# A change to a kernel

A Trainium2 kernel in raw Bass. Each change is traced through the code before it is run; then its result is given, and at the end why.

## The inputs

From the reference program:

~~~python
kernel_name = 'mk_decoder_preln_d4_seqx_r8_040d6f'
~~~

The reference program's inputs, by name, type and shape:

~~~text
x: float32 [8, 128, 128]
ctx_1024: float32 [8, 128, 128]
mask_BxS2_bf1: bool [8, 128]
L0_attn_ln_w: float32 [128]
L0_attn_ln_b: float32 [128]
L0_attn_W_in: float32 [128, 512]
L0_attn_conv_w: float32 [256, 1, 4]
L0_attn_conv_b: float32 [256]
L0_attn_W_xproj: float32 [256, 136]
L0_attn_W_dt: float32 [8, 256]
L0_attn_b_dt: float32 [256]
L0_attn_A_log: float32 [256, 64]
L0_attn_D: float32 [256]
L0_attn_W_out: float32 [256, 128]
L0_xattn_W_q: float32 [128, 128]
L0_xattn_W_kv: float32 [128, 256]
L0_xattn_W_c: float32 [128, 128]
L0_ffn_gate_weight: float32 [8, 128]
L0_ffn_w_gate: float32 [8, 64, 128]
L0_ffn_w_up: float32 [8, 64, 128]
L0_ffn_w_down: float32 [8, 128, 64]
L0_ffn_ws_gate: float32 [128, 128]
L0_ffn_ws_up: float32 [128, 128]
L0_ffn_ws_down: float32 [128, 128]
L1_attn_qkv_w: float32 [384, 128]
L1_attn_qkv_b: float32 [384]
L1_attn_proj_w: float32 [128, 128]
L1_attn_proj_b: float32 [128]
L1_attn_rel_pos_emb: float32 [255, 128]
L1_xattn_W: float32 [128, 256]
L1_xattn_b: float32 [128]
L1_ffn_Wg: float32 [128, 16]
L1_ffn_bg: float32 [16]
L1_ffn_bias: float32 [16]
L1_ffn_W1: float32 [16, 128, 256]
L1_ffn_b1: float32 [16, 256]
L1_ffn_W2: float32 [16, 256, 128]
L1_ffn_b2: float32 [16, 128]
L2_attn_wq: float32 [128, 128]
L2_attn_wk: float32 [128, 32]
L2_attn_wv: float32 [128, 32]
L2_attn_wo: float32 [128, 128]
L2_xattn_w_sim: float32 [384]
L2_xattn_b_sim: float32 [1]
L2_xattn_W_qv: float32 [512, 128]
L2_xattn_b_qv: float32 [128]
L2_ffn_ln1_w: float32 [128]
L2_ffn_ln1_b: float32 [128]
L2_ffn_ln2_w: float32 [128]
L2_ffn_ln2_b: float32 [128]
L2_ffn_Wqkv: float32 [128, 384]
L2_ffn_bqkv: float32 [384]
L2_ffn_Wo: float32 [128, 128]
L2_ffn_bo: float32 [128]
L2_ffn_gate_W: float32 [128, 8]
L2_ffn_fc1_w: float32 [8, 512, 128]
L2_ffn_fc1_b: float32 [8, 512]
L2_ffn_fc2_w: float32 [8, 128, 512]
L2_ffn_fc2_b: float32 [8, 128]
L3_attn_W_attn: float32 [128, 256]
L3_attn_b_attn: float32 [256]
L3_attn_W_k2: float32 [128, 128]
L3_attn_b_k2: float32 [128]
L3_attn_W_proj: float32 [128, 128]
L3_attn_b_proj: float32 [128]
L3_xattn_Wq: float32 [128, 128]
L3_xattn_bq: float32 [128]
L3_xattn_Wk: float32 [128, 128]
L3_xattn_bk: float32 [128]
L3_xattn_Wv: float32 [128, 128]
L3_xattn_bv: float32 [128]
L3_xattn_Wo: float32 [128, 128]
L3_xattn_bo: float32 [128]
L3_ffn_shared_up: float32 [512, 128]
L3_ffn_shared_gate: float32 [512, 128]
L3_ffn_shared_down: float32 [128, 512]
L3_ffn_routed_up: float32 [7, 512, 128]
L3_ffn_routed_gate: float32 [7, 512, 128]
L3_ffn_routed_down: float32 [7, 128, 512]
L3_ffn_router_w: float32 [7, 128]
~~~

## The kernel

This version passes the check below. Parts that the changes do not touch are left out, as marked.

~~~python
from contextlib import ExitStack
import numpy as np
import concourse.bass as bass
from concourse import mybir
F32 = mybir.dt.float32
BF16 = mybir.dt.bfloat16
U8 = mybir.dt.uint8
U32 = mybir.dt.uint32
ACT = mybir.ActivationFunctionType
ALU = mybir.AluOpType
AX = mybir.AxisListType
B, S, D = 8, 128, 128
T = B * S
HALF = 512
H, DH = 16, 8
HG = 4
NG = H // HG
# ... lines 18 to 20 left out
INNER, STATE, RANK, TAPS = 256, 64, 8, 4
IC = INNER // 128
FREQ = S // 2 + 1
class Steps:
    def __init__(self, sem):
        self.sem, self.n, self.i, self.k = sem, 0, None, 0
    def inc(self, instruction):
        instruction.then_inc(self.sem, 1)
        if self.i is None:
            self.n += 1
            return self.n
        self.k += 1
        return self.i * self.per + (self.n + self.k)
    def done(self, engine, instruction):
        engine.wait_ge(self.sem, self.inc(instruction))
# ... lines 36 to 41 left out
class Ring:
    def __init__(self, sem, depth, spare=0):
        self.sem, self.depth, self.spare = sem, depth, spare
        self.start = depth + spare
    def ended(self, n):
        return n + (self.start + 1)
    def free(self, n):
        return n + (self.spare + 1)
def layout(name_shapes):
    table, at = {}, 0
# ... lines 52 to 79 left out
ROWS_AT, ROWS_N = layout(ROWS)
class Model:
    def __init__(self, nc, ctx, dram):
        self.nc, self.dram = nc, dram
        self.n_norm = self.n_attn = self.n_tail = self.n_moe = self.n_route = 0
        def sb(name, shape, dt=F32):
            return ctx.enter_context(nc.sbuf_tensor(name, shape, dt))
        def sem(name):
            return ctx.enter_context(nc.semaphore(name))
        self.X = sb("X", [S, B, D])
        self.XN = sb("XN", [S, B, D])
        self.XNT = sb("XNT", [D, T])
# ... lines 92 to 111 left out
        self.dve_steps, self.pool_steps = Steps(sem("dve_steps")), Steps(sem("pool_steps"))
# ... lines 113 to 120 left out
        self.weighed = Ring(sem("weighed"), 2)
        self.out_done = Ring(sem("out_done"), 2)
        self.proj, self.evac = sem("proj"), sem("evac")
        self.n_proj = self.n_evac = self.n_values = 0
        self.value_done = sem("value_done")
        self.w_loaded = [sem(f"w_loaded{e}") for e in range(2)]
        self.up_done = Ring(sem("up_done"), 2)
        self.act_done = Ring(sem("act_done"), 2)
# ... lines 129 to 135 stand in the diff
        self.sem = sem
    def w(self, name, rows=slice(0, 128)):
        for table, pack in ((MAMBA_AT, self.mamba_pack), (SMALL_AT, self.small_pack)):
            if name in table:
                at, n = table[name]
                return pack[rows, at:at + n]
        raise KeyError(name)
    def row(self, name):
        at, n = ROWS_AT[name]
        return self.row_pack[:, at:at + n]
def bcast_mid(ap, n):
    return ap.unsqueeze(1).to_broadcast([ap.shape[0], n, ap.shape[1]])
def bcast_last(ap, n):
    return ap.unsqueeze(2).to_broadcast([ap.shape[0], ap.shape[1], n])
def start_stage(nc, m):
    d = m.dram
    with nc.Block() as block:
        @block.sync
        def _(sp):
            sp.dma_start(m.X[:], d["x"]).then_inc(m.loaded_x, 16)
            sp.dma_start(m.mamba_pack[:], d["mamba"]).then_inc(m.loaded_mamba, 16)
            sp.dma_start(m.small_pack[:], d["small"]).then_inc(m.loaded_rest, 16)
            sp.dma_start(m.row_pack[:], d["rows"].to_broadcast([128, ROWS_N])).then_inc(m.loaded_rest, 16)
# ... lines 159 to 163 left out
        def _(pool):
            for ring in m.rings["pool"]:
                pool.sem_inc(ring.sem, ring.start)
            nc.gpsimd.memset(m.neghalf[:], -0.5)
        @block.tensor
        def _(pe):
            for ring in m.rings["tensor"]:
                pe.sem_inc(ring.sem, ring.start)
        @block.scalar
        def _(act):
            for ring in m.rings["scalar"]:
                act.sem_inc(ring.sem, ring.start)
        @block.vector
        def _(dve):
            for ring in m.rings["vector"]:
                dve.sem_inc(ring.sem, ring.start)
            dve.wait_ge(m.loaded_x, 16)
            dve.wait_ge(m.loaded_mamba, 16)
            nc.vector.tensor_copy(m.identb[:], m.w("ident"))
            nc.vector.tensor_tensor(m.select2[:], m.w("ident")[:, 0:STATE], m.w("ident")[:, STATE:], ALU.add)
def norm_stage(nc, m, src, dst, weight=None, bias=None):
    with ExitStack() as ctx:
        norm = Norm(nc, m, ctx, src, dst, weight, bias)
        norm.emit(ctx.enter_context(nc.Block()))
class Norm:
    def __init__(self, nc, m, ctx, src, dst, weight=None, bias=None):
        n = m.n_norm
        m.n_norm += 1
        self.nc, self.m, self.n, self.src, self.dst, self.weight, self.bias = nc, m, n, src, dst, weight, bias
        self.stats = ctx.enter_context(nc.sbuf_tensor(f"stats{n}", [S, B, 6], F32))
        self.mv = ctx.enter_context(nc.sbuf_tensor(f"mv{n}", [S, B, 2], F32))
        self.ve = ctx.enter_context(nc.sbuf_tensor(f"ve{n}", [S, B], F32))
        self.rstd = ctx.enter_context(nc.sbuf_tensor(f"rstd{n}", [S, B], F32))
        self.ps = ctx.enter_context(nc.psum_tensor(f"norm_ps{n}", [D, T], F32))
    def emit(self, block, ready=(None, None)):
        nc, m, n, src, dst, ps = self.nc, self.m, self.n, self.src, self.dst, self.ps
        stats, mv, ve, rstd, weight, bias = self.stats, self.mv, self.ve, self.rstd, self.weight, self.bias
# ... lines 201 to 234 left out
        def _(pool):
            for half in range(2):
                bs = slice(half * HB, (half + 1) * HB)
                pool.wait_ge(m.stats_ready, 2 * n + half + 1)
                nc.gpsimd.tensor_tensor(rstd[:, bs], ve[:, bs], m.neghalf[:, bs], ALU.pow).then_inc(m.rstd_ready, 1)
        @block.tensor
        def _(pe):
            for b in range(B):
                pe.wait_ge(m.normed, n * B + b + 1)
                t = nc.tensor.transpose(ps[:, b * S:(b + 1) * S], dst[:, b, :], m.w("ident"))
                if b % 4 == 3:
                    t.then_inc(m.turned, 1)
        @block.scalar
        def _(act):
            act.wait_ge(m.turned, 2 * n + 2)
            copy_turned(nc.scalar, 1)
def project(nc, m, jobs):
    with ExitStack() as ctx:
        ps = [ctx.enter_context(nc.psum_tensor(f"proj_ps{m.n_proj}_{i}", [128, HALF], F32)) for i in range(4)]
        block = ctx.enter_context(nc.Block())
        base_p, base_e = m.n_proj, m.n_evac
        units = [(j, half) for j in range(len(jobs)) for half in range(T // HALF)]
        m.n_proj += len(units)
        m.n_evac += len(units)
        cols = lambda half: slice(half * HALF, (half + 1) * HALF)
        @block.tensor
        def _(pe):
            for u, (j, half) in enumerate(units):
                weights, sources = jobs[j][1:3]
# ... lines 264 to 270 left out
        def _(act):
            for u, (j, half) in enumerate(units):
                out, weights, sources, bias, func = (*jobs[j], None)[:5]
# ... lines 274 to 286 left out
    units = [(j, half) for j in range(len(parts)) for half in range(2)]
    with ExitStack() as ctx:
        ps = [[ctx.enter_context(nc.psum_tensor(f"in_ps{call}_{i}_{k}", [128, HALF], F32))
               for k in range(2 if turn else 1)] for i in range(slots)]
# ... lines 291 to 294 left out
        block = ctx.enter_context(nc.Block())
        base_p, base_e, base_v = m.n_proj, m.n_evac, m.n_values
# ... lines 297 to 299 left out
        cols = lambda half: slice(half * HALF, (half + 1) * HALF)
# ... lines 301 to 343 left out
        def _(pool):
            nc.gpsimd.memset(V[:, :, :, DH:DH + 1], 1.0)
            if turn:
                for u, (j, half) in enumerate(units):
                    pool.wait_ge(m.evac, base_e + u + 1)
                    out = parts[j][0][:, cols(half)].rearrange("p (b s) -> p b s", b=B // 2)
                    nc.gpsimd.tensor_tensor(out, out, swapped[u][:], ALU.add)
# ... lines 351 to 364 left out
    U0, B0 = call * B * NG, call * B
    scale = float(DH) ** -0.5
    with ExitStack() as ctx:
        sb = lambda name, shape, dt=F32: ctx.enter_context(nc.sbuf_tensor(f"{name}_a{call}", shape, dt))
# ... lines 369 to 377 left out
        block = ctx.enter_context(nc.Block())
        ident = m.w("ident")
# ... lines 380 to 497 left out
def out_project(nc, m, O, weight, bias_row=None, bias_times=1.0, target=None, norm=None):
    Y = m.X if target is None else target
# ... lines 500 to 503 left out
        ps = ctx.enter_context(nc.psum_tensor(f"tail_t{n}", [D, T], F32))
        py = ctx.enter_context(nc.psum_tensor(f"tail_y{n}", [S, B, D], F32))
        norm = Norm(nc, m, ctx, *(norm or (m.X, m.XN)))
        block = ctx.enter_context(nc.Block())
        ready = []
        base_p, base_e = m.n_proj, m.n_evac
# ... lines 510 to 515 left out
                t = nc.tensor.transpose(ps[:, b * S:(b + 1) * S], O[:, b, :], m.w("ident"))
# ... lines 517 to 525 left out
        def _(act):
            for half in range(2):
                act.wait_ge(m.proj, base_p + half + 1)
                nc.scalar.activation(OT[:, halves[half]], ps[:, halves[half]], ACT.Copy).then_inc(m.evac, 1)
# ... lines 530 to 540 left out
class EarlyWork:
    def __init__(self, nc, m, ctx):
        self.nc, self.m = nc, m
        self.table = ctx.enter_context(nc.sbuf_tensor("table", [128, 2, H], F32))
        self.tableT = ctx.enter_context(nc.sbuf_tensor("tableT", [H, 2 * S], F32))
        self.mask = m.O[:].rearrange("p b d -> p (b d)")
        self.ps = ctx.enter_context(nc.psum_tensor("table_ps", [H, 2 * S], F32))
    def emit(self, block):
        nc, m, table, tableT, mask, ps = self.nc, self.m, self.table, self.tableT, self.mask, self.ps
# ... lines 550 to 554 left out
        def _(sp):
            sp.wait_ge(copied, 1)
            sp.dma_start(tab, tableT[:]).then_inc(stored, 16)
            sp.wait_ge(stored, 16)
            sp.dma_start(m.pos_bias[:], bass.AP(tab.tensor, tab.offset, [[1, S], [2 * S, H], [1, S]])
                         ).then_inc(m.bias_loaded, 16)
        @block.vector
        def _(dve):
            m.dve_steps.inc(nc.vector.memset(m.q_mask[:], 0.0))
            m.dve_steps.done(dve, nc.vector.memset(m.k_mask[:], 0.0))
            nc.vector.memset(m.q_mask[32:33, :], 1.0)
            nc.vector.memset(m.k_mask[32:33, :], -BIG).then_inc(cleared, 1)
            dve.wait_ge(m.loaded_rest, 96)
            nc.vector.tensor_reduce(table[:], m.rel[:].rearrange("p c (h d) -> p c h d", h=H), AX.X,
                                    ALU.add).then_inc(summed, 1)
        @block.tensor
        def _(pe):
            pe.wait_ge(summed, 1)
            for c in range(2):
                t = nc.tensor.transpose(ps[:, c * 128:(c + 1) * 128], table[:, c, :], m.w("ident"))
            t.then_inc(turned, 1)
# ... lines 576 to 586 left out
        def _(pool):
            pool.wait_ge(widened, 1)
            view = mask.rearrange("p (b s) -> p b s", b=B)
            for out, name in ((m.masked_cos, "rope0c"), (m.masked_sin, "rope0s")):
                nc.gpsimd.tensor_tensor(out[:], view, bcast_mid(m.w(name), B), ALU.mult)
def add_products(nc, m, terms, extra=None, bias_row=None, norm=True, early=False):
    with ExitStack() as ctx:
        py = ctx.enter_context(nc.psum_tensor(f"sum_y{m.n_proj}", [S, B, D], F32))
        norm = Norm(nc, m, ctx, m.X, m.XN) if norm else None
        early = EarlyWork(nc, m, ctx) if early else None
        block = ctx.enter_context(nc.Block())
        ready = []
# ... lines 599 to 603 left out
        def _(pe):
            for b in range(B):
                for k, (source, w) in enumerate(terms):
                    t = nc.tensor.matmul(py[:, b, :], source(b), w, start=(k == 0), stop=(k == len(terms) - 1))
                if b % 4 == 3:
                    t.then_inc(m.proj, 1)
# ... lines 610 to 626 left out
        sb = lambda name, shape, dt=F32: outer.enter_context(nc.sbuf_tensor(name, shape, dt))
# ... lines 628 to 643 left out
                def _(pool):
                    for c in range(IC):
                        nc.gpsimd.memset(padded[c][:, :, 0:TAPS - 1], 0.0)
# ... lines 647 to 669 left out
                def _(act):
                    act.wait_ge(m.dve_steps.sem, v_conv)
                    nc.scalar.activation(u[:], conv[:], ACT.Silu)
# ... lines 673 to 682 left out
            def _(dve):
                for c in range(IC):
                    v = m.dve_steps.inc(nc.vector.scalar_tensor_tensor(
                        out=y[:, c, :], in0=u[:, c, :], scalar=m.w("Dskip")[:, c:c + 1], in1=y[:, c, :],
                        op0=ALU.mult, op1=ALU.add))
                dve.wait_ge(m.dve_steps.sem, v)
                nc.vector.tensor_tensor(y[:], y[:], gate[:], ALU.mult)
        W_out = m.w("W_out").rearrange("p (c n) -> p c n", c=IC)
        add_products(nc, m, [((lambda b, c=c: y[:, c, b * S:(b + 1) * S]), W_out[:, c, :]) for c in range(IC)],
                     extra=m.XN[:], early=True)
# ... lines 693 to 745 left out
        def _(pool):
            for k, (rows, high) in enumerate(((is_b, BC[0]), (is_c, BC[1]))):
                pool.wait_ge(high_ready, k + 1)
                nc.gpsimd.tensor_tensor(rest[rows, :], BCf[rows, :], high[rows, :], ALU.subtract).then_inc(rest_ready, 1)
            pool.wait_ge(mid_ready, 1)
            nc.gpsimd.tensor_tensor(BC[2][:], rest[:], mid[:], ALU.subtract)
def scan_block(nc, m, outer, delta, du, A, BC, y):
    sb = lambda name, shape, dt=F32: outer.enter_context(nc.sbuf_tensor(name, shape, dt))
# ... lines 754 to 761 left out
    Y = [ps_ctx.enter_context(nc.psum_tensor(f"Y{c}", [128, T], F32)) for c in range(IC)]
# ... lines 763 to 779 left out
        def _(pe):
            for ring in (spread_b, spread_c):
                pe.sem_inc(ring.sem, ring.start)
        @block.scalar
        def _(act):
            for ring in (c_copied, decayed):
                act.sem_inc(ring.sem, ring.start)
        @block.vector
        def _(dve):
            for ring in (fed, scanned):
                dve.sem_inc(ring.sem, ring.start)
            dve.sem_inc(first_summed, 1)
    with nc.Block() as block:
        @block.tensor
        def _(pe):
            def spread(out, n, c):
# ... lines 796 to 803 left out
                    t = nc.tensor.matmul(Y[c][:, halves[half]], m.w("ident"), hC[c][p][:, halves[half]],
                                         start=start, stop=stop, skip_group_check=True)
# ... lines 806 to 826 left out
        def _(act):
            with act.Fori(0, STATE // PASS) as i:
                for k in range(PASS):
                    n, p = i * PASS + k, k % 2
                    for c in range(IC):
# ... lines 832 to 836 left out
                        if c == 0:
                            act.wait_ge(spread_c.sem, spread_c.ended(n))
                            act.wait_ge(weighed.sem, i * (2 * PASS) + (2 * k + 2))
                            nc.scalar.activation(Cs[p][:], Cp[:], ACT.Copy).then_inc(c_copied.sem, 1)
        @block.vector
        def _(dve):
            with dve.Fori(0, STATE // PASS) as i:
                for k in range(PASS):
                    n, p = i * PASS + k, k % 2
                    dve.wait_ge(spread_b.sem, spread_b.ended(n))
                    for c in range(IC):
                        use = i * (2 * PASS) + (2 * k + c)
                        dve.wait_ge(scanned.sem, scanned.ended(use) - 2)
                        nc.vector.tensor_tensor(inp[c][:], du[:, c, :], Bp[:], ALU.mult).then_inc(fed.sem, 1)
                    for c in range(IC):
                        use = i * (2 * PASS) + (2 * k + c)
                        dve.wait_ge(fed.sem, fed.ended(use))
                        dve.wait_ge(decayed.sem, decayed.ended(use))
# ... lines 855 to 864 left out
            nc.vector.tensor_tensor(y[:, 0, :], y[:, 0, :], Y[0][:], ALU.add)
            nc.vector.tensor_copy(y[:, 1, :], Y[1][:])
        @block.gpsimd
        def _(pool):
            with pool.Fori(0, STATE // PASS) as i:
                for k in range(PASS):
                    n, p = i * PASS + k, k % 2
                    pool.wait_ge(c_copied.sem, c_copied.ended(n))
                    for c in range(IC):
                        use = i * (2 * PASS) + (2 * k + c)
                        pool.wait_ge(scanned.sem, scanned.ended(use))
                        if c == 1:
                            pool.wait_ge(summed1, n + 1)
                        elif k == 2:
                            pool.wait_ge(first_summed, i + 2)
                        else:
# ... lines 881 to 908 stand in the diff
                steps.done(dve, nc.vector.memset(val[:], -1.0))
# ... lines 910 to 927 stand in the diff
            steps.done(dve, nc.vector.tensor_copy(indexf[:], index[:, :, 0:2]))
            if kind in ("sigmoid", "softmax_all"):
                eps, times = (1e-20, 2.5) if kind == "sigmoid" else (1e-9, 1.0)
                steps.done(dve, nc.vector.scalar_tensor_tensor(out=tmp[:], in0=best[:, :, 0], scalar=eps,
                                                               in1=best[:, :, 1], op0=ALU.add, op1=ALU.add))
                steps.done(dve, nc.vector.reciprocal(tmp[:], tmp[:]))
                for k in range(2):
# ... lines 935 to 942 stand in the diff
            for k in range(2):
                out = comb if k == 0 else eq[:]
                steps.done(dve, nc.vector.tensor_tensor(out, bcast_mid(m.w("iota16")[:, 0:EP], B),
# ... lines 946 to 971 stand in the diff
                t = nc.scalar.activation(val[:, :, 0:E], val[:, :, 0:E], ACT.Exp)
# ... lines 973 to 980 stand in the diff
    m.n_hunit += 2 * E * FC if gated else 0
    call = m.n_moe
    m.n_moe += 1
    F = FC * 128
# ... lines 985 to 990 stand in the diff
        G = [ctx.enter_context(nc.psum_tensor(f"G{call}_{i}", [128, HALF], F32)) for i in range(2)]
        U = [ctx.enter_context(nc.psum_tensor(f"U{call}_{i}", [128, HALF], F32)) for i in range(2)] if gated else G
# ... lines 993 to 998 stand in the diff
        def _(sp):
            with sp.Fori(0, E // 2) as i:
                for e in range(2):
                    sp.wait_ge(m.y_done.sem, i * 4 + m.y_done.ended(S0 + 2 * e - 3))
                    sp.dma_start(W[e][:], weights[bass.ds(i * 2 + e, 1)].squeeze(0)).then_inc(m.w_loaded[e], 16)
        @block.tensor
        def _(pe):
            with pe.Fori(0, E // 2) as i:
                def up(s):
                    e, half = s // 2, s % 2
                    if half == 0:
                        pe.wait_ge(m.w_loaded[e], i * 16 + 16 * (E0 // 2 + 1))
                    for fc in range(FC):
                        u = unit(i, s, fc)
                        pe.wait_ge(m.act_done.sem, m.act_done.free(u + U0))
                        at = slice(fc * 128, (fc + 1) * 128)
                        cols = slice(half * HALF, (half + 1) * HALF)
                        t = nc.tensor.matmul(G[fc % 2][:], W[e][:, at], m.XNT[:, cols], start=True, stop=True)
                        if gated:
                            pe.wait_ge(m.h_done.sem, m.h_done.free(u + H0))
                            at = slice(F + fc * 128, F + (fc + 1) * 128)
                            t = nc.tensor.matmul(U[fc % 2][:], W[e][:, at], m.XNT[:, cols], start=True, stop=True)
                        t.then_inc(m.up_done.sem, 1)
                def to_down(s):
                    e = s // 2
                    last = unit(i, s, FC - 1)
                    if gated:
                        pe.wait_ge(m.h_done.sem, m.h_done.ended(last + H0))
                    else:
                        pe.wait_ge(m.act_done.sem, m.act_done.ended(last + U0))
                    pe.wait_ge(m.added.sem, m.added.free(i * 16 + (4 * (S0 + s) + 3)))
# ... lines 1030 to 1038 left out
        def _(act):
            with act.Fori(0, E // 2) as i:
                for s in range(4):
                    for fc in range(FC):
                        u = unit(i, s, fc)
                        act.wait_ge(m.up_done.sem, m.up_done.ended(u + U0))
                        if gated:
                            act.wait_ge(m.h_done.sem, m.h_done.free(u + H0))
                            t = nc.scalar.activation(silu[fc % 2][:], G[fc % 2][:], func)
                        else:
                            if fc == 0:
                                act.wait_ge(m.y_done.sem, m.y_done.free(i * 4 + (S0 + s)))
                            t = nc.scalar.activation(hid[s % 2][:, fc, :], G[fc % 2][:], func,
                                                     bias=W[s // 2][:, down + F + fc:down + F + fc + 1])
                        t.then_inc(m.act_done.sem, 1)
        @block.vector
        def _(dve):
            with dve.Fori(0, E // 2) as i:
                def gate(s):
                    for fc in range(FC):
                        u = unit(i, s, fc)
                        if fc == 0:
                            dve.wait_ge(m.y_done.sem, m.y_done.free(i * 4 + (S0 + s)))
                        dve.wait_ge(m.act_done.sem, m.act_done.ended(u + U0))
                        nc.vector.tensor_tensor(hid[s % 2][:, fc, :], silu[fc % 2][:], U[fc % 2][:],
                                                ALU.mult).then_inc(m.h_done.sem, 1)
                def add(s):
                    n = i * 16 + 4 * (S0 + s)
                    dve.wait_ge(m.y_done.sem, m.y_done.ended(i * 4 + (S0 + s)))
# ... lines 1068 to 1114 stand in the diff
        QT, KT = sb("QT", [D, T]), sb("KT", [D, T])
        V = sb("V", [S, B, H, DH + 1])
        four = lambda a: (lambda half: a[:, half * (B // 2):(half + 1) * (B // 2), :])
        attention_inputs(nc, m, [(QT, m.XNT, m.w("L0x_q"), m.w("L0x_qs")), (KT, m.CT, m.w("L0x_k"), m.w("L0x_ks"))],
                         V, m.CT, m.w("L0x_v"), turn=(four(m.masked_cos), four(m.masked_sin)))
        attend(nc, m, QT, KT, V, m.O, token_masks=(m.q_mask, m.k_mask))
    out_project(nc, m, m.O, m.w("L0x_o"))
def attention1(nc, m):
    with ExitStack() as ctx:
        sb = lambda name, shape, dt=F32: ctx.enter_context(nc.sbuf_tensor(f"{name}_a1", shape, dt))
        QT, KT = sb("QT", [D, T]), sb("KT", [D, T])
        V = sb("V", [S, B, H, DH + 1])
        BN = HALF // S
        bias = sb("bias", [S, H, S])
        ps_ctx = ExitStack()
        ps = [ps_ctx.enter_context(nc.psum_tensor(f"bias_ps{g}", [S, HALF], F32)) for g in range(NG)]
        base = m.n_proj
        m.n_proj += NG
        with nc.Block() as block:
            @block.vector
            def _(dve):
                dve.wait_ge(m.bias_loaded, 16)
                nc.vector.scalar_tensor_tensor(out=m.pos_bias[:], in0=m.pos_bias[:], scalar=float(DH) ** 0.5,
                                               in1=bcast_mid(m.w("causal_flip"), H), op0=ALU.mult,
                                               op1=ALU.add).then_inc(m.bias_scaled, 1)
            @block.tensor
            def _(pe):
                pe.wait_ge(m.bias_scaled, 1)
                for g in range(NG):
                    nc.tensor.matmul(ps[g][:], m.w("flip"), m.pos_bias[:, g * BN:(g + 1) * BN, :], start=True,
                                     stop=True).then_inc(m.proj, 1)
            @block.scalar
            def _(act):
                for g in range(NG):
                    act.wait_ge(m.proj, base + g + 1)
                    nc.scalar.activation(bias[:, g * BN:(g + 1) * BN, :], ps[g][:].rearrange("p (h k) -> p h k", h=BN),
                                         ACT.Copy)
# ... lines 1152 to 1161 left out
            def _(dve):
                m.dve_steps.done(dve, nc.vector.tensor_reduce(
                    mean[:], m.CT[:].rearrange("p (b s) -> p b s", b=B), AX.X, ALU.add))
                nc.vector.tensor_scalar(mean[:], mean[:], 1.0 / S, None, ALU.mult)
# ... lines 1166 to 1168 left out
def ffn1_stage(nc, m):
    expert_stage(nc, m, "L1f", 16, 2, "softmax_two", ACT.Relu, m.dram["L1f_w"],
                 rows=(m.row("L1f_bg"), m.row("L1f_bias")), b2=m.w("L1f_b2", slice(0, 16)))
def attention2(nc, m):
    with ExitStack() as ctx:
        sb = lambda name, shape, dt=F32: ctx.enter_context(nc.sbuf_tensor(f"{name}_a2", shape, dt))
# ... lines 1175 to 1181 left out
def bidirectional2(nc, m):
    with ExitStack() as outer:
        sb = lambda name, shape, dt=F32: outer.enter_context(nc.sbuf_tensor(f"{name}_x2", shape, dt))
        hw, P, PTs = sb("hw", [D, T]), sb("P", [S, B, S]), sb("PTs", [S, T])
        F2, F3, F4 = (sb(name, [D, T]) for name in ("F2", "F3", "F4"))
        top, total, best = sb("top", [S, B]), sb("total", [S, B]), sb("best", [S, B])
        batt, btop, btotal = sb("batt", [B, S]), sb("btop", [B, 1]), sb("btotal", [B, 1])
        battT, hc = sb("battT", [S, B]), sb("hc", [D, B])
        steps = m.dve_steps
        halves = [slice(0, HALF), slice(HALF, T)]
        with ExitStack() as ctx:
            sim = ctx.enter_context(nc.psum_tensor("sim", [S, B, S], F32))
            small = ctx.enter_context(nc.psum_tensor("small_x2", [S, 256], F32))
            base_p, base_e = m.n_proj, m.n_evac
# ... lines 1196 to 1207 left out
                    v["best"] = steps.inc(nc.vector.tensor_scalar(best[:], best[:], m.row("L2x_bsim"), None, ALU.add))
# ... lines 1209 to 1229 left out
                    pe.wait_ge(steps.sem, v["best"])
                    nc.tensor.transpose(small[0:B, 128:256], best[:], m.w("ident")).then_inc(m.proj, 2)
                @block.scalar
                def _(act):
                    act.wait_ge(steps.sem, v["shift"])
                    nc.scalar.activation(P[:], P[:], ACT.Exp).then_inc(m.evac, 1)
                    act.wait_ge(steps.sem, v["bshift"])
                    nc.scalar.activation(batt[:], batt[:], ACT.Exp).then_inc(m.evac, 1)
        with ExitStack() as ctx:
# ... lines 1239 to 1241 left out
            base_p, base_e = m.n_proj, m.n_evac
# ... lines 1243 to 1247 left out
                    nc.tensor.transpose(small[:, 0:B], batt[:], m.w("ident", slice(0, B))[:, 0:B]).then_inc(m.proj, 1)
                    for b in range(B):
                        t = nc.tensor.transpose(pt[:, b * S:(b + 1) * S], P[:, b, :], m.w("ident"))
# ... lines 1251 to 1285 left out
        add_products(nc, m, [((lambda b, f=f: f[:, b * S:(b + 1) * S]), w[:, k * D:(k + 1) * D])
                             for k, f in enumerate((m.XNT, F2, F3, F4))], bias_row=m.row("L2x_b"))
# ... lines 1288 to 1290 left out
        sb = lambda name, shape, dt=F32: ctx.enter_context(nc.sbuf_tensor(f"{name}_b2", shape, dt))
# ... lines 1292 to 1300 left out
        def _(dve):
            nc.vector.tensor_tensor(m.X[:], m.X[:], m.XN[:], ALU.add)
# ... lines 1303 to 1306 left out
        sb = lambda name, shape, dt=F32: ctx.enter_context(nc.sbuf_tensor(f"{name}_a3", shape, dt))
# ... lines 1308 to 1318 left out
                def _(pe):
                    for b in range(B):
                        t = nc.tensor.transpose(later[0:S - 1, b, :], m.XNT[:, b * S + 1:(b + 1) * S], m.w("ident"))
                    t.then_inc(m.proj, 1)
                @block.vector
                def _(dve):
                    dve.wait_ge(m.proj, base + 1)
                    v4 = lambda a: a.rearrange("p b (h d) -> p b h d", h=H)
                    for b in range(B):
                        heads = lambda a: a[0:S - 1, b, :].rearrange("p (h d) -> p h d", h=H)
                        nc.vector.tensor_tensor(V[0:S - 1, b, :, 0:DH], heads(later), heads(m.O), ALU.subtract)
# ... lines 1330 to 1332 left out
            def _(dve):
                nc.vector.scalar_tensor_tensor(out=m.O[:], in0=O2[:], scalar=m.w("row1"), in1=m.O[:], op0=ALU.mult,
                                               op1=ALU.add)
    out_project(nc, m, m.O, m.w("L3a_o"), m.row("L3a_bo"), bias_times=2.0)
def autocorrelation3(nc, m):
    steps = m.dve_steps
    TOP = 4
    with ExitStack() as outer:
        sb = lambda name, shape, dt=F32: outer.enter_context(nc.sbuf_tensor(f"{name}_x3", shape, dt))
# ... lines 1342 to 1344 left out
        re, im, tmp = sb("re", [FREQ, T]), sb("im", [FREQ, T]), sb("tmp", [FREQ, T])
        res, ims = sb("res", [FREQ, B * H]), sb("ims", [FREQ, B * H])
        corr, best, index = sb("corr", [128, S]), sb("best", [128, 8]), sb("index", [128, 8], U32)
        indexf, wt, one = sb("indexf", [128, TOP]), sb("wt", [128, TOP]), sb("one", [128, 1])
# ... lines 1349 to 1358 left out
        base_p, base_e = m.n_proj, m.n_evac
# ... lines 1360 to 1412 left out
                nc.tensor.transpose(pw[:, 0:128], wvec[:], m.w("ident")).then_inc(m.proj, 1)
# ... lines 1414 to 1417 left out
            def _(act):
                act.wait_ge(steps.sem, v["shift"])
                nc.scalar.activation(wt[:], wt[:], ACT.Exp).then_inc(m.evac, 2)
# ... lines 1421 to 1427 left out
        ps = ctx.enter_context(nc.psum_tensor(f"lin_ps{m.n_proj}", [S, B, D], F32))
        block = ctx.enter_context(nc.Block())
# ... lines 1430 to 1432 left out
        def _(pe):
            for b in range(B):
                t = nc.tensor.matmul(ps[:, b, :], source[:, b * S:(b + 1) * S], weight, start=True, stop=True)
                if b % 4 == 3:
                    t.then_inc(m.proj, 1)
        @block.vector
        def _(dve):
            for half in range(2):
                dve.wait_ge(m.proj, base + half + 1)
                bs = slice(4 * half, 4 * half + 4)
                nc.vector.tensor_tensor(out[:, bs, :], ps[:, bs, :], bcast_mid(bias_row, B // 2), ALU.add)
# ... lines 1444 to 1454 left out
            def _(sp):
                if stages < 3:
                    sp.wait_ge(m.bias_loaded, 16)
                sp.dma_start(dram["out"], m.X[:]).then_inc(m.stored, 16)
                sp.wait_ge(m.stored, 16)
# ... lines 1460 to 1462 left out
def pack(table, total, arrays, rows=128):
    out = np.zeros((rows, total), np.float32)
    for name, (at, n) in table.items():
# ... lines 1466 to 1559 left out
    gate, up, down = (np.concatenate([i[f"L3_ffn_routed_{n}"], i[f"L3_ffn_shared_{n}"][None]]).transpose(0, 2, 1)
                      for n in ("gate", "up", "down"))
    out["L3f_w"] = np.concatenate([gate, up, by_chunks(down)], axis=2)
    return {k: np.ascontiguousarray(v) for k, v in out.items()}
def kernel(**inputs):
# ... lines 1565 to 1578 left out
    dram = {name: nc.dram_tensor(name, list(v.shape), mybir.dt.from_np(v.dtype), kind="ExternalInput").ap()
            for name, v in arrays.items()}
    dram["rel_table"] = nc.dram_tensor("rel_table", [H, 2 * S], F32, kind="Internal").ap()
    dram["out"] = nc.dram_tensor("out", [S, B, D], F32, kind="ExternalOutput").ap()
# ... lines 1583 to 1585 left out
~~~

## The check

Each version is built for the chip and then run in the instruction-level simulator with its race detector on. The run must end, and the outputs must be finite and agree with the reference within bounds. A version can fail by a data race, a semaphore race, a deadlock, NaN or inf, wrong values, a read of memory that it has not written, or a refusal by the build. The simulator fills memory that was never written with NaN and refuses most reads of bytes that still belong to an earlier tile.

## Change 1, to the kernel above

~~~diff
--- before.py
+++ after.py
@@ -129,7 +129,9 @@
         self.h_done = Ring(sem("h_done"), 2)
         self.y_done = Ring(sem("y_done"), 2, spare=1)
         self.added = Ring(sem("added"), 8)
-        self.n_expert = self.n_unit = self.n_hunit = 0
+        self.n_expert = self.n_unit = self.n_hunit = self.n_b2 = 0
+        self.logits_done, self.route_exped = sem("logits_done"), sem("route_exped")
+        self.comb_turned, self.comb_copied, self.b2_done = sem("comb_turned"), sem("comb_copied"), sem("b2_done")
         self.rings = {"pool": [self.kq], "tensor": [self.scored, self.p_turned, self.weighed, self.up_done, self.y_done],
                       "vector": [self.shifted, self.out_done, self.h_done, self.added],
                       "scalar": [self.exped, self.pt_copied, self.act_done]}
@@ -881,28 +883,28 @@
                             pool.wait_ge(others_summed, i * (PASS - 1) + (k + 1 - k // 2))
                         nc.gpsimd.tensor_tensor(hC[c][p][:], h[c][p][:], Cs[p][:], ALU.mult).then_inc(weighed.sem, 1)
     ps_ctx.close()
-def route(nc, m, E, weight, kind, comb, combT=None, rows=()):
-    n = m.n_route
-    m.n_route += 1
-    EP = 16 if E > 8 else 8
-    with ExitStack() as ctx:
+class Route:
+    def __init__(self, nc, m, ctx, E, weight, kind, comb, rows=()):
+        self.nc, self.m, self.E, self.weight, self.kind, self.comb, self.rows = nc, m, E, weight, kind, comb, rows
+        self.n = n = m.n_route
+        m.n_route += 1
+        self.EP = EP = 16 if E > 8 else 8
         sb = lambda name, shape, dt=F32: ctx.enter_context(nc.sbuf_tensor(f"{name}_r{n}", shape, dt))
-        val, eq = sb("val", [S, B, EP]), sb("eq", [S, B, EP])
-        best, index = sb("best", [S, B, 8]), sb("index", [S, B, 8], U32)
-        indexf, wt, tmp = sb("indexf", [S, B, 2]), sb("wt", [S, B, 2]), sb("tmp", [S, B])
-        ps = ctx.enter_context(nc.psum_tensor(f"logits{n}", [S, B, EP], F32))
-        psT = ctx.enter_context(nc.psum_tensor(f"combT_ps{n}", [16, T], F32))
-        block = ctx.enter_context(nc.Block())
-        base_p, base_e = m.n_proj, m.n_evac
-        m.n_proj += 1 if combT is None else 3
-        m.n_evac += 4
+        self.val, self.eq = sb("val", [S, B, EP]), sb("eq", [S, B, EP])
+        self.best, self.index = sb("best", [S, B, 8]), sb("index", [S, B, 8], U32)
+        self.indexf, self.wt, self.tmp = sb("indexf", [S, B, 2]), sb("wt", [S, B, 2]), sb("tmp", [S, B])
+        self.ps = ctx.enter_context(nc.psum_tensor(f"logits{n}", [S, B, EP], F32))
+    def emit(self, block):
+        nc, m, n, E, EP, kind, comb = self.nc, self.m, self.n, self.E, self.EP, self.kind, self.comb
+        val, eq, best, index, indexf = self.val, self.eq, self.best, self.index, self.indexf
+        wt, tmp, ps = self.wt, self.tmp, self.ps
         v = {}
         @block.vector
         def _(dve):
             steps = m.dve_steps
-            dve.wait_ge(m.proj, base_p + 1)
+            dve.wait_ge(m.logits_done, n + 1)
             if kind == "sigmoid":
-                dve.wait_ge(m.evac, base_e + 1)
+                dve.wait_ge(m.route_exped, n + 1)
                 steps.done(dve, nc.vector.tensor_scalar(val[:], val[:], 1.0, None, ALU.add))
                 steps.done(dve, nc.vector.reciprocal(val[:], val[:]))
             elif kind == "softmax_all":
@@ -910,18 +912,20 @@
                 steps.done(dve, nc.vector.tensor_reduce(tmp[:], ps[:, :, 0:E], AX.X, ALU.max))
                 v["shifted"] = steps.inc(nc.vector.tensor_tensor(val[:, :, 0:E], ps[:, :, 0:E], bcast_last(tmp[:], E),
                                                                  ALU.subtract))
-                dve.wait_ge(m.evac, base_e + 1)
+                dve.wait_ge(m.route_exped, n + 1)
                 steps.done(dve, nc.vector.tensor_reduce(tmp[:], val[:, :, 0:E], AX.X, ALU.add))
                 steps.done(dve, nc.vector.reciprocal(tmp[:], tmp[:]))
                 steps.done(dve, nc.vector.tensor_tensor(val[:, :, 0:E], val[:, :, 0:E], bcast_last(tmp[:], E),
                                                         ALU.mult))
             else:
                 steps.done(dve, nc.vector.tensor_copy(val[:], ps[:]))
-                for row in rows:
+                for row in self.rows:
                     steps.done(dve, nc.vector.tensor_tensor(val[:], val[:], bcast_mid(row, B), ALU.add))
             for b in range(B):
                 k = steps.inc(nc.vector.max(best[:, b, :], val[:, b, :]))
             dve.wait_ge(steps.sem, k)
+            if kind == "softmax_two":
+                v["second"] = steps.inc(nc.vector.tensor_tensor(tmp[:], best[:, :, 1], best[:, :, 0], ALU.subtract))
             for b in range(B):
                 k = steps.inc(nc.vector.max_index(index[:, b, :], best[:, b, :], val[:, b, :]))
             dve.wait_ge(steps.sem, k)
@@ -935,8 +939,7 @@
                     steps.done(dve, nc.vector.scalar_tensor_tensor(
                         out=wt[:, :, k], in0=best[:, :, k], scalar=times, in1=tmp[:], op0=ALU.mult, op1=ALU.mult))
             else:
-                v["second"] = steps.inc(nc.vector.tensor_tensor(tmp[:], best[:, :, 1], best[:, :, 0], ALU.subtract))
-                dve.wait_ge(m.evac, base_e + 1)
+                dve.wait_ge(m.route_exped, n + 1)
                 steps.done(dve, nc.vector.tensor_scalar(wt[:, :, 0], tmp[:], 1.0, None, ALU.add))
                 steps.done(dve, nc.vector.reciprocal(wt[:, :, 0], wt[:, :, 0]))
                 steps.done(dve, nc.vector.tensor_tensor(wt[:, :, 1], wt[:, :, 0], tmp[:], ALU.mult))
@@ -946,26 +949,18 @@
                                                         bcast_last(indexf[:, :, k], EP), ALU.is_equal))
                 steps.done(dve, nc.vector.tensor_tensor(out, out, bcast_last(wt[:, :, k], EP), ALU.mult))
             steps.done(dve, nc.vector.tensor_tensor(comb, comb, eq[:], ALU.add))
-            v["comb"] = steps.n
-            if combT is not None:
-                dve.wait_ge(m.proj, base_p + 2)
-                steps.inc(nc.vector.tensor_copy(combT, psT[0:EP, :]))
             if kind == "softmax_all":
                 steps.done(dve, nc.vector.memset(comb[:, :, E:E + 1], 1.0))
+        self.comb_value = m.dve_steps.n
         @block.tensor
         def _(pe):
             for b in range(B):
-                t = nc.tensor.matmul(ps[:, b, 0:E], m.XNT[:, b * S:(b + 1) * S], weight, start=True, stop=True)
-            t.then_inc(m.proj, 1)
-            if combT is not None:
-                pe.wait_ge(m.dve_steps.sem, v["comb"])
-                for b in range(B):
-                    t = nc.tensor.transpose(psT[0:EP, b * S:(b + 1) * S], comb[:, b, :], m.w("ident"))
-                t.then_inc(m.proj, 2)
+                t = nc.tensor.matmul(ps[:, b, 0:E], m.XNT[:, b * S:(b + 1) * S], self.weight, start=True, stop=True)
+            t.then_inc(m.logits_done, 1)
         @block.scalar
         def _(act):
             if kind == "sigmoid":
-                act.wait_ge(m.proj, base_p + 1)
+                act.wait_ge(m.logits_done, n + 1)
                 t = nc.scalar.activation(val[:], ps[:], ACT.Exp, scale=-1.0)
             elif kind == "softmax_all":
                 act.wait_ge(m.dve_steps.sem, v["shifted"])
@@ -973,8 +968,10 @@
             else:
                 act.wait_ge(m.dve_steps.sem, v["second"])
                 t = nc.scalar.activation(tmp[:], tmp[:], ACT.Exp)
-            t.then_inc(m.evac, 4)
-def experts(nc, m, E, FC, weights, func, comb, gated=False, last=False):
+            t.then_inc(m.route_exped, 1)
+def expert_stage(nc, m, layer, routed, FC, kind, func, weights, rows=(), b2=None, gated=False, last=False):
+    E = 8 if gated else routed
+    EP = 16 if E > 8 else 8
     E0, S0, U0, H0 = m.n_expert, 2 * m.n_expert, m.n_unit, m.n_hunit
     m.n_expert += E
     m.n_unit += 2 * E * FC
@@ -985,6 +982,8 @@
     down = 2 * F if gated else F
     with ExitStack() as ctx:
         sb = lambda name, shape, dt=F32: ctx.enter_context(nc.sbuf_tensor(f"{name}_e{call}", shape, dt))
+        comb = sb("comb", [S, B, EP])
+        route = Route(nc, m, ctx, routed, m.w(f"{layer}_router"), kind, comb[:], rows)
         W = [sb(f"W{i}", [128, down + F + (0 if gated else FC)]) for i in range(2)]
         hid = [sb(f"hid{i}", [128, FC, HALF]) for i in range(2)]
         silu = [sb(f"silu{i}", [128, HALF]) for i in range(2)]
@@ -993,6 +992,7 @@
         Y = [ctx.enter_context(nc.psum_tensor(f"Y{call}_{i}", [S, B // 2, D], F32)) for i in range(2)]
         norm = None if last else Norm(nc, m, ctx, m.X, m.XN)
         block = ctx.enter_context(nc.Block())
+        route.emit(block)
         unit = lambda i, s, fc: i * (4 * FC) + (s * FC + fc)
         order = [("up", 0), ("up", 1), ("down", 0), ("up", 2), ("down", 1), ("up", 3), ("down", 2), ("down", 3)]
         @block.sync
@@ -1068,47 +1068,122 @@
                     dve.wait_ge(m.added.sem, m.added.ended(n - 1))
                     for b in range(B // 2):
                         x = m.X[:, (s % 2) * (B // 2) + b, :]
-                        at = i * 2 + ((s % 2) * (B // 2) + b) * comb.shape[2] + s // 2
+                        at = i * 2 + ((s % 2) * (B // 2) + b) * EP + s // 2
                         nc.vector.scalar_tensor_tensor(
-                            out=x, in0=Y[s % 2][:, b, :], scalar=comb.rearrange("p b e -> p (b e)")[:, bass.ds(at, 1)],
+                            out=x, in0=Y[s % 2][:, b, :], scalar=comb[:].rearrange("p b e -> p (b e)")[:, bass.ds(at, 1)],
                             in1=x, op0=ALU.mult, op1=ALU.add).then_inc(m.added.sem, 1)
                 for what, s in order:
                     if what == "down":
                         add(s)
                     elif gated:
                         gate(s)
+        done = m.added.ended(8 * (E0 + E) - 1)
+        ready = ((m.added.sem, done - 4), (m.added.sem, done))
+        if b2 is not None:
+            combT = sb("combT", [EP, T])
+            k = m.n_b2
+            m.n_b2 += 2
+            ready = []
+            @block.tensor
+            def _(pe):
+                pe.wait_ge(m.dve_steps.sem, route.comb_value)
+                for b in range(B):
+                    t = nc.tensor.transpose(norm.ps[0:EP, b * S:(b + 1) * S], comb[:, b, :], m.w("ident"))
+                    if b % 4 == 3:
+                        t.then_inc(m.comb_turned, 1)
+                pe.wait_ge(m.act_done.sem, m.act_done.ended(2 * E * FC - 1 + U0))
+                for b in range(B):
+                    if b % 4 == 0:
+                        pe.wait_ge(m.comb_copied, k + b // 4 + 1)
+                    t = nc.tensor.matmul(G[b // 4][:, b % 4 * D:(b % 4 + 1) * D], combT[:, b * S:(b + 1) * S], b2,
+                                         start=True, stop=True)
+                    if b % 4 == 3:
+                        t.then_inc(m.b2_done, 1)
+            @block.scalar
+            def _(act):
+                for half in range(2):
+                    act.wait_ge(m.comb_turned, k + half + 1)
+                    cols = slice(half * HALF, (half + 1) * HALF)
+                    nc.scalar.activation(combT[:, cols], norm.ps[0:EP, cols], ACT.Copy).then_inc(m.comb_copied, 1)
+            @block.vector
+            def _(dve):
+                dve.wait_ge(m.added.sem, done)
+                for half in range(2):
+                    dve.wait_ge(m.b2_done, k + half + 1)
+                    x = m.X[:, half * (B // 2):(half + 1) * (B // 2), :]
+                    term = G[half][:].rearrange("p (b d) -> p b d", b=B // 2)
+                    ready.append((m.dve_steps.sem, m.dve_steps.inc(nc.vector.tensor_tensor(x, x, term, ALU.add))))
         if norm is not None:
-            done = m.added.ended(8 * (E0 + E) - 1)
-            norm.emit(block, ((m.added.sem, done - 4), (m.added.sem, done)))
+            norm.emit(block, ready)
 def ffn0_stage(nc, m):
     C, EC = 5, 4
+    units = [(c, half) for c in range(C) for half in range(2)]
+    spreads = [(c, half) for c in range(EC) for half in range(2)]
+    cols = lambda half: slice(half * HALF, (half + 1) * HALF)
     with ExitStack() as ctx:
         sb = lambda name, shape, dt=F32: ctx.enter_context(nc.sbuf_tensor(f"{name}_f0", shape, dt))
-        comb, combT = sb("comb", [S, B, 8]), sb("combT", [8, T])
+        comb, combT = sb("comb", [S, B, 8]), sb("combT", [128, T])
         hid, up = sb("hid", [128, C, T]), sb("up", [128, C, T])
-        spread = sb("spread", [128, EC, T])
-        route(nc, m, 8, m.w("L0f_router"), "sigmoid", comb[:], combT[:])
         wg, wu, wd = (m.w(f"L0f_{k}") for k in "gud")
         at = lambda c: slice(c * 128, (c + 1) * 128)
-        jobs = [(hid[:, c, :], [wg[:, at(c)]], [m.XNT[:]], None, ACT.Silu) for c in range(C)]
-        jobs += [(up[:, c, :], [wu[:, at(c)]], [m.XNT[:]], None) for c in range(C)]
-        jobs += [(spread[:, c, :], [m.w("L0f_sel", slice(0, 8))[:, at(c)]], [combT[:]], None) for c in range(EC)]
-        project(nc, m, jobs)
-        with nc.Block() as block:
+        hid_ready, spread_done, spread_used = (m.sem(n) for n in ("f0_hidden", "f0_spread", "f0_spread_used"))
+        with ExitStack() as inner:
+            psum = lambda name: [inner.enter_context(nc.psum_tensor(f"{name}_f0_{i}", [128, HALF], F32))
+                                 for i in range(2)]
+            G, U, P = psum("G"), psum("U"), psum("P")
+            route = Route(nc, m, inner, 8, m.w("L0f_router"), "sigmoid", comb[:])
+            block = inner.enter_context(nc.Block())
+            base_p, base_e = m.n_proj, m.n_evac
+            m.n_proj += len(units)
+            m.n_evac += len(units)
+            k = m.n_b2
+            m.n_b2 += 2
+            route.emit(block)
+            @block.tensor
+            def _(pe):
+                for u, (c, half) in enumerate(units):
+                    if u >= 2:
+                        pe.wait_ge(m.evac, base_e + u - 1)
+                    for ps, w in ((G, wg), (U, wu)):
+                        t = nc.tensor.matmul(ps[u % 2][:], w[:, at(c)], m.XNT[:, cols(half)], start=True, stop=True)
+                    t.then_inc(m.proj, 1)
+                    if u == 5:
+                        pe.wait_ge(m.dve_steps.sem, route.comb_value)
+                        for b in range(B):
+                            t = nc.tensor.transpose(P[b // 4][0:8, b % 4 * S:(b % 4 + 1) * S], comb[:, b, :],
+                                                    m.w("ident"))
+                            if b % 4 == 3:
+                                t.then_inc(m.comb_turned, 1)
+                pe.wait_ge(m.comb_copied, k + 2)
+                for u, (c, half) in enumerate(spreads):
+                    if u >= 2:
+                        pe.wait_ge(spread_used, u - 1)
+                    nc.tensor.matmul(P[u % 2][:], m.w("L0f_sel")[:, at(c)], combT[:, cols(half)], start=True,
+                                     stop=True).then_inc(spread_done, 1)
+            @block.scalar
+            def _(act):
+                for u, (c, half) in enumerate(units):
+                    act.wait_ge(m.proj, base_p + u + 1)
+                    nc.scalar.activation(hid[:, c, cols(half)], G[u % 2][:], ACT.Silu)
+                    nc.scalar.activation(up[:, c, cols(half)], U[u % 2][:], ACT.Copy).then_inc(m.evac, 1)
+            @block.gpsimd
+            def _(pool):
+                for u, (c, half) in enumerate(units):
+                    pool.wait_ge(m.evac, base_e + u + 1)
+                    x = hid[:, c, cols(half)]
+                    nc.gpsimd.tensor_tensor(x, x, up[:, c, cols(half)], ALU.mult).then_inc(hid_ready, 1)
             @block.vector
             def _(dve):
-                m.dve_steps.done(dve, nc.vector.tensor_tensor(hid[:], hid[:], up[:], ALU.mult))
-                nc.vector.tensor_tensor(hid[:, 0:EC, :], hid[:, 0:EC, :], spread[:], ALU.mult)
+                m.dve_steps.done(dve, nc.vector.memset(combT[:], 0.0))
+                for half in range(2):
+                    dve.wait_ge(m.comb_turned, k + half + 1)
+                    nc.vector.tensor_copy(combT[0:8, cols(half)], P[half][0:8, :]).then_inc(m.comb_copied, 1)
+                for u, (c, half) in enumerate(spreads):
+                    dve.wait_ge(spread_done, u + 1)
+                    dve.wait_ge(hid_ready, u + 1)
+                    x = hid[:, c, cols(half)]
+                    nc.vector.tensor_tensor(x, x, P[u % 2][:], ALU.mult).then_inc(spread_used, 1)
         add_products(nc, m, [((lambda b, c=c: hid[:, c, b * S:(b + 1) * S]), wd[:, at(c)]) for c in range(C)])
-def expert_stage(nc, m, layer, E, FC, kind, func, weights, rows=(), b2=None, gated=False, last=False):
-    EP = 16 if E > 8 else 8
-    with ExitStack() as ctx:
-        sb = lambda name, shape, dt=F32: ctx.enter_context(nc.sbuf_tensor(f"{name}_{layer}", shape, dt))
-        comb, combT = sb("comb", [S, B, EP]), sb("combT", [EP, T])
-        route(nc, m, E, m.w(f"{layer}_router"), kind, comb[:], combT[:] if b2 is not None else None, rows)
-        if b2 is not None:
-            add_products(nc, m, [((lambda b: combT[:, b * S:(b + 1) * S]), b2)], norm=False)
-        experts(nc, m, 8 if gated else E, FC, weights, func, comb[:], gated, last=last)
 def cross_attention0(nc, m):
     with ExitStack() as ctx:
         sb = lambda name, shape, dt=F32: ctx.enter_context(nc.sbuf_tensor(f"{name}_x0", shape, dt))
~~~

### Trace

**1. The diff, hunk by hunk.**
- Model: a counter `n_b2` and five semaphores, `logits_done`, `route_exped`, `comb_turned`, `comb_copied`, `b2_done`.
- `route` becomes class `Route` with `emit(block)`. The `combT` branch goes, `proj`/`evac` become `logits_done`/`route_exped`, and "second" moves before `max_index`.
- `expert_stage` absorbs `experts`. Route tensors, `comb`, W, G, Y and the norm share one context and one block.
- The b2 term moves to the end: transposes into `norm.ps`, ACT copies to `combT`, matmuls into G, DVE adds to X.
- `ffn0_stage`: `project` is replaced by a pipelined block over G, U, P with Route inside. `combT` becomes 128 rows, and `spread` in SBUF is gone.

**2. PSUM space.** In ffn0, G, U and P take six banks and logits (8·8·4 = 256 B) one more, so 7 of 8. The ungated expert stage has logits 1, G 2, Y 2, norm 2: 7. The gated one without a norm has logits 1, G 2, U 2, Y 2: 7. With a norm it would be 9, but the call that sets `last` is in left-out lines. Does the small logits tensor in front of G push G across a bank? In the old ffn0, a 256 B logits tensor preceded `psT`, whose fourth 512 B transpose would then have covered 1792 to 2304. That version was accepted, which fits bank-rounded allocation, though the allocator itself is not shown.

**3. SBUF.** ffn0 loses the 16 KiB `spread`. The expert stage gains about 1.7 KiB of route tensors at EP=16, and `combT` was already there. Growth is small, so no sum is needed.

**4. Route counters.** Each Route gives one `t.then_inc(m.logits_done, 1)` and one `t.then_inc(m.route_exped, 1)`, and the waits ask for n+1 with n = 0, 1, ... from `n_route`. The counts match. For softmax_two, "second" writes `tmp` after the wait on `k` for the maxima; ACT waits for `v["second"]` and exponentiates `tmp`; DVE next touches `tmp` after `dve.wait_ge(m.route_exped, n + 1)`. The `max_index` and `indexf` instructions in between leave `tmp` alone. The Trainium skill's PSUM page calls the VectorE queue strict FIFO, so later DVE increments do not stand in for "second".

**5. ffn0, PE against ACT.** For u=0 and u=1 there is no wait, writing G[0],U[0] and G[1],U[1]. For u=2, `pe.wait_ge(m.evac, base_e + u - 1)` asks for base+1, given after unit 0's copy of U[0]; the Silu read of G[0] precedes it on ACT. For u=9 it asks for base+8, unit 7. At u=5 PE waits for `route.comb_value`. DVE's route needs only the logits, issued first, and ACT's exponential, first on ACT. No cycle appears.

**6. ffn0, spread.** The `combT` memset is waited out, then rows 0:8 are copied per half. PE passes `k + 2` only after both P banks are read. Spread u=2 waits for `spread_used` 1, and u=7 for 6: right for two slots. `hid_ready` u+1 follows Pool's product for the same (c, half), since both lists enumerate alike; units 8 and 9 have no spread. Rows 8 to 127 of `combT` are zero. The selector's other rows come from `out = np.zeros((rows, total), np.float32)`, so they are finite and contribute nothing.

**7. ffn0, the shared counters.** It runs `k = m.n_b2` and `m.n_b2 += 2`: k = 0, then `n_b2` = 2. Increments given: `t.then_inc(m.comb_turned, 1)` at b=3 and b=7, so 2; `.then_inc(m.comb_copied, 1)` per half, so 2. The question is whether the third semaphore sharing k, `b2_done`, gets two as well. Every `then_inc` in this block targets `proj`, `comb_turned`, `spread_done`, `evac`, `hid_ready`, `comb_copied` or `spread_used`, apart from those of Route. `b2_done` stays 0.

**8. The expert stage with b2.** `ffn1_stage` passes `b2=m.w("L1f_b2", slice(0, 16))`. Layer 0's feed-forward is built before layer 1's; the list of stage calls is left out, but the layer names give that order. So here k = 2.
- PE transposes raise `comb_turned` from 2 to 3 and 4; ACT waits for 3 and 4. Met.
- ACT copies raise `comb_copied` from 2 to 3 and 4; PE waits for 3 and 4. Met.
- PE matmuls raise `b2_done` from 0 to 1 at b=3 and 2 at b=7.
- DVE runs `dve.wait_ge(m.b2_done, k + half + 1)`: 3 for half 0, 4 for half 1.

The largest value `b2_done` can reach is 2. The name is new in this change and its only increment is the PE one in this function, twice per call. DVE, in order, never passes half 0.

**9. What hangs behind it.** The DVE additions into X are never issued, so the norm emitted after them does not proceed on DVE. PE then waits in the norm on `m.normed`, and the block does not end. Could another b2 stage supply the missing two? A later stage lies behind this block, and an earlier one would add 2 to `n_b2` and to `b2_done` alike, leaving the gap of 2.

**10. Remaining places.** Reuse of G: `m.act_done.ended(2 * E * FC - 1 + U0)` is 2·E·FC − 1 + U0 + 3, exactly the total of initial 2 plus all units, so ACT's reads of G are over. Reuse of `norm.ps`: ACT's copies end before the second-half b2 matmuls, and the norm's transposes come later on PE. ACT copying half 0 while PE fills half 1 touches different banks. Operands: `combT[:, 128 columns]` is 16×128 and b2 is 16×128, giving 128×128 in G; legal. Pool touches SBUF only. These close.

**11. Weighing.** The unmet wait is certain on every schedule where ffn0 precedes ffn1, and no race or bad read was found ahead of it. The remaining doubt is the left-out stage list. The forecast is a hang in layer 1's expert stage: DVE waits for `b2_done` ≥ 3 while it stops at 2, because ffn0 advances `n_b2` without raising `b2_done`.

Verdict before the run: it deadlocks (chance of passing: 4 in 100).

### Result

The version deadlocked.

~~~text
DeadlockException: Deadlock detected!
simulate(): machine quiescent with 26 timeline(s) still parked — deadlock:
  core 0 I-4203: parked on SemWait { wait: SyncWait { sync_type: semaphore, id: 136, ant_name: Some("b2_done"), wait_mode: sem_ge_imm, wait_value: Some(3), wait_reg: None }, receive_overhead_ns: 7 }
  core 0 I-4247: parked on SemWait { wait: SyncWait { sync_type: semaphore, id: 110, ant_name: Some("stats_ready"), wait_mode: sem_ge_imm, wait_value: Some(15), wait_reg: None }, receive_overhead_ns: 35 }
  core 0 I-4253: parked on SemWait { wait: SyncWait { sync_type: semaphore, id: 112, ant_name: Some("normed"), wait_mode: sem_ge_imm, wait_value: Some(57), wait_reg: None }, receive_overhead_ns: 29 }
[cut]
~~~

## Trying a fix

Steps 7 and 8 found it: the wait in the message, `b2_done` ≥ 3, is half 0's `k + half + 1` with k = 2. Waits 15 on `stats_ready` and 57 on `normed` are norm n = 7, queued behind it. `b2_done` needs its own counter.

~~~diff
--- before.py
+++ after.py
@@ -130,5 +130,5 @@
         self.y_done = Ring(sem("y_done"), 2, spare=1)
         self.added = Ring(sem("added"), 8)
-        self.n_expert = self.n_unit = self.n_hunit = self.n_b2 = 0
+        self.n_expert = self.n_unit = self.n_hunit = self.n_b2 = self.n_b2_done = 0
         self.logits_done, self.route_exped = sem("logits_done"), sem("route_exped")
         self.comb_turned, self.comb_copied, self.b2_done = sem("comb_turned"), sem("comb_copied"), sem("b2_done")
@@ -1084,4 +1084,6 @@
             k = m.n_b2
             m.n_b2 += 2
+            base_b = m.n_b2_done
+            m.n_b2_done += 2
             ready = []
             @block.tensor
@@ -1110,5 +1112,5 @@
                 dve.wait_ge(m.added.sem, done)
                 for half in range(2):
-                    dve.wait_ge(m.b2_done, k + half + 1)
+                    dve.wait_ge(m.b2_done, base_b + half + 1)
                     x = m.X[:, half * (B // 2):(half + 1) * (B // 2), :]
                     term = G[half][:].rearrange("p (b d) -> p b d", b=B // 2)
~~~

The new counter grows only where PE gives two `b2_done` increments, so the first such call waits for 1 and 2, and any later one starts from the true count. `comb_turned` and `comb_copied` keep k, which both stages raise. No tensor or semaphore is added. The remaining risk is a race or wrong value in the b2 additions, the norm after them or the gated stages, none of which the failing run completed. Chance of passing: 88 in 100.

The patched version passed the check.

The run confirms that the separate base meets the `b2_done` waits, that the norm behind them goes on, and that no further fault shows in this check; the patched version was not run on a chip. The patch cures the fault and gives up neither an overlap nor a part of the change. Its three hunks were run only together. `ffn0_stage`, the only other printed place that advances `n_b2`, needs no mending.

## Why change 1 failed

The rule comes from the code: a base must advance by what its own semaphore receives. Before the change the waits of `route` on `proj` and `evac` used a base per semaphore, `base_p` and `base_e`, each counter advancing by what its semaphore got, and the b2 term went through `add_products`, with no `b2_done` to count. A chip would hang too (not run): the Trainium skill's page "Debugging Trainium Hangs" names unsatisfiable semaphore waits as a usual cause of kernel hangs.

The trace in hindsight. Steps 7 and 8 decided it, and what they conclude holds. In step 7 the list of `then_inc` targets leaves out `dve_steps`, which the `combT` memset raises through `done`; its conclusion that `b2_done` stays 0 there stands.

Step 8 took the stage order from layer names because the list of calls is left out; the failing run's wait value bears out a base of 2. Step 2 inferred bank rounding and left the gated stage with a norm open; the build did reach simulation. Step 11 named no second fault, and the patched version passed with none showing.

To carry over. When a change lets several semaphores share one base counter, count for every function that advances it how many increments each of those semaphores receives there; a wait whose base runs ahead of its own semaphore hangs unless increments that it was not meant to count make up the gap, and one whose base lags behind can pass too early.
